# A change to a kernel

A Trainium2 kernel in Tile for eight cores. Each change is traced through the code before it is run; then its result is given, and at the end why.

## The inputs

From the reference program:

~~~python
kernel_name = 'mk_audio_tower_d1_tok_audfeat1024_r4_1b0c00'
~~~

The reference program's inputs, by name, type and shape, before any split over the cores:

~~~text
x: bfloat16 [16, 375, 256]
L0_tok_W: bfloat16 [256, 768]
L0_tok_b: bfloat16 [256]
L0_attn_Wi: bfloat16 [768, 256]
L0_attn_conv_w: bfloat16 [384, 1, 4]
L0_attn_conv_b: bfloat16 [384]
L0_attn_Wg: bfloat16 [768, 384]
L0_attn_bg: bfloat16 [768]
L0_attn_forget_base: bfloat16 [384]
L0_attn_Wo: bfloat16 [256, 384]
L0_ffn_w1: bfloat16 [1024, 256]
L0_ffn_b1: bfloat16 [1024]
L0_ffn_w2: bfloat16 [256, 1024]
L0_ffn_b2: bfloat16 [256]
~~~

## The kernel

This version passes the check below.

~~~python
from concourse import mybir, bass
from concourse.masks import make_identity
from concourse.replica_groups import get_cc_xor_peer_info
A = mybir.ActivationFunctionType
O = mybir.AluOpType
BF = mybir.dt.bfloat16
F = mybir.dt.float32
U16 = mybir.dt.uint16
ET = mybir.EngineType
NT = 369
TP = 123
def input_shard_spec():
    return {"x": (("core_a", "core_b", "hbm"), None, None)}
def kernel(tc, ins, outs):
    nc = tc.nc
    act, dve, pool, pe, sp = nc.scalar, nc.vector, nc.gpsimd, nc.tensor, nc.sync
    x = ins["x"][:, :, :].rearrange("b t f -> (b t) f")
    out_view = outs[0][:, :, :].rearrange("(r b) (j p) f -> b j p r f", r=8, p=TP)
    with (
        tc.tile_pool(name="p", bufs=1) as p,
        tc.tile_pool(name="w", bufs=4) as wk,
        tc.tile_pool(name="ps", bufs=1, space=bass.MemoryType.PSUM) as ps_pool,
        tc.manual_schedule(),
    ):
        warm = p.tile([128, 256], BF, name="warm")
        dve.memset(warm[:], 0.0)
        ident = p.tile([128, 128], BF, name="ident")
        make_identity(nc, ident[:])
        xT = [p.tile([128, 2, 384], BF, name=f"xT{b}") for b in range(2)]
        xoff = [0, 9]
        WT = p.tile([128, 6, 256], BF, name="WT")
        WiT = p.tile([128, 2, 768], BF, name="WiT")
        WgT = p.tile([128, 3, 768], BF, name="WgT")
        WoT = p.tile([128, 3, 256], BF, name="WoT")
        w1T = p.tile([128, 2, 1024], BF, name="w1T")
        w2T = p.tile([128, 8, 256], BF, name="w2T")
        sp.dma_start_transpose(xT[0][:], x[0:384, :])
        sp.dma_start_transpose(WT[:], ins["L0_tok_W"][:, :])
        rows = p.tile([20, 128], BF, name="rows")
        sp.dma_start(out=rows[14:20, :], in_=ins["L0_attn_bg"][:].rearrange("(c p) -> c p", p=128))
        sp.dma_start_transpose(xT[1][:], x[366:750, :])
        sp.dma_start_transpose(WiT[:], ins["L0_attn_Wi"][:, :])
        sp.dma_start_transpose(WgT[:], ins["L0_attn_Wg"][:, :])
        cw = p.tile([128, 3, 4], BF, name="cw")
        act.dma_start(out=cw[:], in_=ins["L0_attn_conv_w"][:, :, :].rearrange("(c p) o k -> p c (o k)", p=128))
        act.dma_start(out=rows[3:6, :], in_=ins["L0_attn_forget_base"][:].rearrange("(c p) -> c p", p=128))
        act.dma_start(out=rows[0:3, :], in_=ins["L0_attn_conv_b"][:].rearrange("(c p) -> c p", p=128))
        act.dma_start(out=rows[6:14, :], in_=ins["L0_ffn_b1"][:].rearrange("(c p) -> c p", p=128))
        tokb = p.tile([128, 256], BF, name="tokb")
        pool.memset(tokb[:], 0.0)
        act.dma_start(out=tokb[0:1], in_=ins["L0_tok_b"][:].unsqueeze(0))
        act.preload_act_table_set("natural_log_exp_and_others")
        bgr = p.tile([128, 768], BF, name="bgr")
        pool.memset(bgr[:], 0.0)
        b2bc = p.tile([128, 256], BF, name="b2bc")
        sp.dma_start(out=bgr[0:1], in_=ins["L0_attn_bg"][:].unsqueeze(0))
        sp.dma_start_transpose(w1T[:], ins["L0_ffn_w1"][:, :])
        sp.dma_start_transpose(w2T[:], ins["L0_ffn_w2"][:, :])
        sp.dma_start_transpose(WoT[:], ins["L0_attn_Wo"][:, :])
        sp.dma_start(out=b2bc[:], in_=ins["L0_ffn_b2"][:].partition_broadcast(128))
        ones = p.tile([128, NT], BF, name="ones")
        dve.memset(ones[:], 1.0)
        mhalf3 = p.tile([128, 3], F, name="mhalf3")
        dve.memset(mhalf3[:], -0.5)
        mhalf = p.tile([128, 1], F, name="mhalf")
        dve.memset(mhalf[:], -0.5)
        c1 = p.tile([128, 1], F, name="c1")
        dve.memset(c1[:], 1.0 + 1e-6)
        one = p.tile([128, 1], F, name="one")
        dve.memset(one[:], 1.0)
        o256 = p.tile([128, 128], BF, name="o256")
        dve.memset(o256[:], 1.0 / 256)
        o1024 = p.tile([128, 128], BF, name="o1024")
        dve.memset(o1024[:], 1.0 / 1024)
        gu = [p.tile([128, 3, 372], BF, name=f"gu{b}") for b in range(2)]
        for b in range(2):
            pool.memset(gu[b][:, :, 0:3], 0.0)
        h1 = [p.tile([TP, 3, 256], BF, name=f"h1_{b}") for b in range(2)]
        h2 = [p.tile([TP, 3, 256], BF, name=f"h2_{b}") for b in range(2)]
        hb = [p.tile([TP, 3, 256], F, name=f"hb_{b}") for b in range(2)]
        mine = [p.tile([TP, 3, 256], BF, name=f"mine_{b}") for b in range(2)]
        every = [[p.tile([TP, 8, 256], BF, name=f"every_{b}{j}") for j in range(3)] for b in range(2)]
        hn1T = [p.tile([128, 2, NT], BF, name=f"hn1T_{b}") for b in range(2)]
        hn2T = [p.tile([128, 2, NT], BF, name=f"hn2T_{b}") for b in range(2)]
        gg = [p.tile([128, 3, NT], BF, name=f"gg_{b}") for b in range(2)]
        uu = [p.tile([128, 3, NT], BF, name=f"uu_{b}") for b in range(2)]
        th = [p.tile([128, 3, NT], F, name=f"th_{b}") for b in range(2)]
        si = [p.tile([128, 3, NT], BF, name=f"si_{b}") for b in range(2)]
        al = [p.tile([128, 3, NT], F, name=f"al_{b}") for b in range(2)]
        a2 = [p.tile([128, 3, NT], F, name=f"a2_{b}") for b in range(2)]
        be = [p.tile([128, 3, NT], BF, name=f"be_{b}") for b in range(2)]
        xt = [p.tile([128, 3, NT], BF, name=f"xt_{b}") for b in range(2)]
        hs = [p.tile([128, 3, NT], BF, name=f"hs_{b}") for b in range(2)]
        y = [p.tile([128, 3, NT], BF, name=f"y_{b}") for b in range(2)]
        g1 = [p.tile([128, 8, NT], BF, name=f"g1_{b}") for b in range(2)]
        w1s = p.tile([128, 2, 1024], BF, name="w1s")
        w1a = p.tile([128, 2, 1024], BF, name="w1a")
        w2s = p.tile([128, 8, 256], BF, name="w2s")
        w2a = p.tile([128, 8, 256], BF, name="w2a")
        al1 = p.tile([128, 2, 512], BF, name="al1")
        al2 = p.tile([128, 256], BF, name="al2")
        cwf = p.tile([128, 3, 4], F, name="cwf")
        diag = p.tile([128, 12, 128], BF, name="diag")
        cols = p.tile([128, 20], F, name="cols")
        convb, fb, b1c = cols[:, 0:3], cols[:, 3:6], cols[:, 6:14]
        bgh = p.tile([128, 6], F, name="bgh")
        nabs = p.tile([128, 3], F, name="nabs")
        sps = p.tile([128, 3], F, name="sps")
        spl = p.tile([128, 3], F, name="spl")
        kk = p.tile([128, 3], F, name="kk")
        psum = ps_pool.tile([128, 8, 512], F, name="psum")
        ring = {"banks": [4, 5, 6, 7], "n": 0}
        def tm():
            bank = ring["banks"][ring["n"] % len(ring["banks"])]
            ring["n"] += 1
            return psum[:, bank]
        def set_ring(*banks):
            ring["banks"], ring["n"] = banks, 0
        class LN:
            mv = None
            def __init__(self, dst, res):
                self.dst = dst
                self.res = res
                self.h = tm()[0:TP, 0:256]
            def copy(self):
                act.copy(out=self.res, in_=self.h)
            def st1(self):
                self.st = wk.tile([TP, 6], F, name="st")
                dve.bn_stats(out=self.st[:], in_=self.h)
            def st2(self):
                if self.mv is None:
                    self.mv = wk.tile([TP, 2], F, name="mv")
                dve.bn_aggr(out=self.mv[:], in_=self.st[:])
            def st3(self):
                self.rs = wk.tile([TP, 1], F, name="rs")
                dve.tensor_scalar(out=self.rs[:], in0=self.mv[:, 1:2], scalar1=1e-5, scalar2=None, op0=O.add)
                pool.tensor_tensor(out=self.rs[:], in0=self.rs[:], in1=mhalf[0:TP], op=O.pow)
            def stats(self):
                self.st1()
                self.st2()
                self.st3()
            def norm(self, src=None):
                self.hn = wk.tile([TP, 256], BF, name="hn")
                dve.tensor_scalar(out=self.hn[:], in0=self.res if src is None else src, scalar1=self.mv[:, 0:1], scalar2=self.rs[:], op0=O.subtract, op1=O.mult)
            def transpose(self):
                self.pt = tm().bitcast(BF)[:, 0:248].rearrange("p (k t) -> p k t", k=2)[:, :, 0:TP]
                for k in range(2):
                    pe.transpose(self.pt[:, k], self.hn[:, 128 * k:128 * (k + 1)], ident[0:TP, 0:TP])
            def evac(self, eng=None):
                if eng is act:
                    act.copy(out=self.dst, in_=self.pt)
                else:
                    dve.tensor_copy(out=self.dst, in_=self.pt)
        def rstd(ts):
            n = len(ts)
            mv, rs = ts[0].mv3, ts[0].rs3
            j = ts[0].j
            dve.tensor_scalar(out=rs[:, j:j + n], in0=mv[:, j:j + n, 1], scalar1=1e-5, scalar2=None, op0=O.add)
            pool.tensor_tensor(out=rs[:, j:j + n], in0=rs[:, j:j + n], in1=mhalf3[0:TP, 0:n], op=O.pow)
        def share(ts):
            mv3 = wk.tile([TP, 3, 2], F, name="mv3")
            rs3 = wk.tile([TP, 3], F, name="rs3")
            for j, t in enumerate(ts):
                t.j, t.mv3, t.rs3 = j, mv3, rs3
                t.mv, t.rs = mv3[:, j], rs3[:, j:j + 1]
        def stats2(ta, tb):
            ta.st1()
            tb.st1()
            ta.st2()
            tb.st2()
            ta.st3()
            tb.st3()
        def tok(b, j):
            t = LN(hn1T[b][:, :, TP * j:TP * (j + 1)], h1[b][:, j])
            for o in range(3):
                for k in range(2):
                    s = xoff[b] + 3 * o + TP * j
                    pe.matmul(t.h, xT[b][:, k, s:s + TP], WT[:, 2 * o + k, :], start=(o == 0 and k == 0), stop=False)
            pe.matmul(t.h, ones[:, 0:TP], tokb[:], start=False, stop=True)
            return t
        def warmup(n, bank=None):
            pw = tm() if bank is None else psum[:, bank]
            for _ in range(n):
                pe.matmul(pw[:, 0:256], warm[:, 0:128], warm[:], start=True, stop=True)
        def fm(bank, *parts):
            for i, mm in enumerate(parts):
                for n, (l, r) in enumerate(mm):
                    pe.matmul(psum[:, bank + i, 0:NT], l, r, start=(n == 0), stop=(n == len(mm) - 1))
            return psum[:, bank:bank + len(parts), 0:NT]
        def mm_wi(b, c):
            return [(WiT[:, k, 128 * c:128 * (c + 1)], hn1T[b][:, k]) for k in range(2)]
        def mm_conv(b, c):
            return [(diag[:, 4 * c + k], gu[b][:, c, k:k + NT]) for k in range(4)]
        def mm_wg(b, c):
            bias = [] if b == 0 else [(bgr[:, 128 * c:128 * (c + 1)], ones[:])]
            return bias + [(WgT[:, k, 128 * c:128 * (c + 1)], uu[b][:, k]) for k in range(3)]
        def uu_evac(b, c, ps):
            dve.tensor_scalar(out=uu[b][:, c], in0=ps, scalar1=convb[:, c:c + 1], scalar2=None, op0=O.add)
        def uu_evac_act(b, c, ps):
            act.activation(out=uu[b][:, c], in_=ps, func=A.Identity, bias=convb[:, c:c + 1])
        def tanh(b, c, ps, bias=None):
            dst = th[b][:, c] if c < 3 else si[b][:, c - 3]
            if bias is None:
                act.activation(out=dst, in_=ps, func=A.Tanh, scale=0.5)
            else:
                act.activation(out=dst, in_=ps, func=A.Tanh, scale=0.5, bias=bias)
        def tanh2(b, c, ps):
            dst = th[b][:, c:c + 2] if c < 3 else si[b][:, c - 3:c - 1]
            act.activation(out=dst, in_=ps, func=A.Tanh, scale=0.5)
        def gated_u1(b):
            dve.tensor_scalar(out=si[b][:], in0=si[b][:], scalar1=1.0, scalar2=None, op0=O.add)
        def gated_u2(b):
            dve.tensor_tensor(out=si[b][:], in0=si[b][:], in1=uu[b][:], op=O.mult)
        def alpha(b, c):
            act.activation(out=al[b][:, c], in_=th[b][:, c], func=A.Exp, scale=kk[:, c:c + 1], bias=kk[:, c:c + 1])
        def alpha2(b, c, eng=pool):
            eng.tensor_tensor(out=a2[b][:, c], in0=al[b][:, c], in1=al[b][:, c], op=O.mult)
        def beta(b, c0, c1_):
            act.activation(out=be[b][:, c0:c1_], in_=a2[b][:, c0:c1_], func=A.Sqrt, scale=-1.0, bias=c1[:])
        def make_xt(b, c0, c1_):
            dve.tensor_tensor(out=xt[b][:, c0:c1_], in0=be[b][:, c0:c1_], in1=si[b][:, c0:c1_], op=O.mult)
        def scan(b, c):
            dve.tensor_tensor_scan(out=hs[b][:, c], data0=al[b][:, c], data1=xt[b][:, c], initial=0.0, op0=O.mult, op1=O.add)
        def gate(b, c, eng=dve):
            eng.tensor_tensor(out=y[b][:, c], in0=gg[b][:, c], in1=hs[b][:, c], op=O.mult)
        def wo(b, j, t=None, cs=range(3)):
            if t is None:
                t = LN(hn2T[b][:, :, TP * j:TP * (j + 1)], h2[b][:, j])
                pe.matmul(t.h, ident[0:TP, 0:TP], h1[b][:, j], start=True, stop=False)
                t.mm = None
            for c in cs:
                t.mm = pe.matmul(t.h, y[b][:, c, TP * j:TP * (j + 1)], WoT[:, c, :], start=False, stop=(c == 2))
            return t
        def ffn1(b, t0_, t1_, cs=range(8), banks=(0, 1, 2, 3)):
            n = t1_ - t0_
            for c in cs:
                ps = psum[:, banks[c % len(banks)], 0:n]
                for k in range(2):
                    pe.matmul(ps, w1s[:, k, 128 * c:128 * (c + 1)], hn2T[b][:, k, t0_:t1_], start=(k == 0), stop=(k == 1))
                act.activation(out=g1[b][:, c, t0_:t1_], in_=ps, func=A.Gelu, bias=b1c[:, c:c + 1])
        def add_b2(b, j):
            pool.tensor_tensor(out=hb[b][:, j], in0=h2[b][:, j], in1=b2bc[0:TP], op=O.add)
        def ffn2(b, j, ps, cs=range(8)):
            ps = ps[0:TP, 0:256]
            for c in cs:
                pe.matmul(ps, g1[b][:, c, TP * j:TP * (j + 1)], w2s[:, c], start=(c == 0), stop=(c == 7))
            if 7 in cs:
                return finish(b, j, ps)
        def ffn2_pair(b, j, bank, cs, end=True):
            for c in cs:
                for i in range(2):
                    pe.matmul(bank[0:TP, 256 * i:256 * i + 256], g1[b][:, c, TP * (j + i):TP * (j + i + 1)], w2s[:, c], start=(c == 0 and i == 0), stop=(c == 7 and i == 1))
            if end and 7 in cs:
                return [finish(b, j + i, bank[0:TP, 256 * i:256 * i + 256]) for i in range(2)]
        def finish(b, j, ps):
            return dve.tensor_tensor(out=mine[b][:, j], in0=ps, in1=hb[b][:, j], op=O.add)
        def sign1(dst, src):
            dve.tensor_scalar(out=dst, in0=src, scalar1=-(2.0 ** -126), scalar2=2.0 ** -126, op0=O.max, op1=O.min)
        def sign2(dst):
            dve.tensor_scalar(out=dst, in0=dst, scalar1=2.0 ** 126, scalar2=None, op0=O.mult)
        def magnitude(dst, src):
            dve.tensor_scalar(out=dst.bitcast(U16), in0=src.bitcast(U16), scalar1=0x7FFF, scalar2=None, op0=O.bitwise_and)
        def scale_w1(k, i):
            pool.tensor_tensor(out=w1s[:, k, 512 * i:512 * (i + 1)], in0=w1s[:, k, 512 * i:512 * (i + 1)], in1=al1[:, i], op=O.mult)
        def scale_w2(q):
            pool.tensor_tensor(out=w2s[:, 2 * q:2 * q + 2], in0=w2s[:, 2 * q:2 * q + 2], in1=al2[:].unsqueeze(1).to_broadcast([128, 2, 256]), op=O.mult)
        warmup(18)
        dve.tensor_copy(out=cwf[:], in_=cw[:])
        for n in range(12):
            dve.tensor_scalar(out=diag[:, n], in0=ident[:], scalar1=cwf[:, n // 4, n % 4:n % 4 + 1], scalar2=None, op0=O.mult)
        t0 = [tok(0, 0)]
        pcol = psum[:, 0].bitcast(BF)[:, 0:20]
        pe.transpose(pcol, rows[:], ident[0:20, 0:20])
        dve.tensor_copy(out=cols[:], in_=pcol)
        dve.scalar_tensor_tensor(out=nabs[:], in0=fb, scalar=-1.0, in1=fb, op0=O.mult, op1=O.min)
        act.activation(out=sps[:], in_=nabs[:], func=A.Exp)
        act.activation(out=spl[:], in_=sps[:], func=A.Ln, bias=one[:])
        t0 += [tok(0, 1), tok(0, 2)]
        t0[0].stats()
        t0[0].copy()
        t0[1].stats()
        t0[1].copy()
        t0[2].st1()
        t0[2].copy()
        act.preload_act_table_set("gelu_and_others")
        t0[0].norm()
        t0[2].st2()
        t0[1].norm()
        t0[2].st3()
        t1 = [tok(1, 0)]
        t0[0].transpose()
        t0[0].evac()
        t1[0].st1()
        t1[0].copy()
        t1.append(tok(1, 1))
        t0[2].norm()
        t0[1].transpose()
        t1[0].st2()
        t0[1].evac()
        t0[2].transpose()
        t1.append(tok(1, 2))
        t0[2].evac()
        t1[1].st1()
        t1[1].copy()
        t1[0].st3()
        t1[1].st2()
        t1[2].st1()
        t1[2].copy()
        t1[1].st3()
        dve.scalar_tensor_tensor(out=kk[:], in0=fb, scalar=0.0, in1=spl[:], op0=O.max, op1=O.add)
        ps_a = fm(0, mm_wi(0, 3), mm_wi(0, 4))
        t1[2].st2()
        dve.tensor_copy(out=gu[0][:, 0, 3:372], in_=ps_a[:, 0])
        act.copy(out=gu[0][:, 1, 3:372], in_=ps_a[:, 1])
        t1[2].st3()
        t1[0].norm()
        t1[1].norm()
        ps_b = fm(2, mm_wi(0, 5), mm_wi(0, 0))
        act.copy(out=gu[0][:, 2, 3:372], in_=ps_b[:, 0])
        act.activation(out=gg[0][:, 0], in_=ps_b[:, 1], func=A.Gelu)
        ps_c = fm(0, mm_wi(0, 1), mm_wi(0, 2))
        act.activation(out=gg[0][:, 1:3], in_=ps_c, func=A.Gelu)
        set_ring(6, 7, 5)
        t1[2].norm()
        dve.tensor_scalar(out=kk[:], in0=kk[:], scalar1=-4.0, scalar2=None, op0=O.mult)
        dve.tensor_scalar(out=bgh[:], in0=cols[:, 14:20], scalar1=0.5, scalar2=None, op0=O.mult)
        for j in range(3):
            t1[j].transpose()
            t1[j].evac()
        ps_a = fm(2, mm_conv(0, 0), mm_conv(0, 1))
        magnitude(w1a[:], w1T[:])
        uu_evac(0, 0, ps_a[:, 0])
        sign1(w1s[:], w1T[:])
        uu_evac_act(0, 1, ps_a[:, 1])
        act.preload_act_table_set("exp_and_others")
        ps_b = fm(4, mm_conv(0, 2))
        uu_evac(0, 2, ps_b[:, 0])
        ps_a = fm(0, mm_wi(1, 3), mm_wi(1, 4))
        ps_b = fm(6, mm_wi(1, 5))
        act.copy(out=gu[1][:, 0, 3:372], in_=ps_a[:, 0])
        dve.tensor_copy(out=gu[1][:, 1, 3:372], in_=ps_a[:, 1])
        dve.tensor_copy(out=gu[1][:, 2, 3:372], in_=ps_b[:, 0])
        pool.tensor_scalar(out=WoT[:], in0=WoT[:], scalar1=0.5, scalar2=None, op0=O.mult)
        ps_a = fm(2, mm_wg(0, 0), mm_wg(0, 1))
        ps_b = fm(5, mm_wg(0, 2))
        ps_c = fm(0, mm_conv(1, 0))
        tanh(0, 0, ps_a[:, 0], bgh[:, 0:1])
        tanh(0, 1, ps_a[:, 1], bgh[:, 1:2])
        alpha(0, 0)
        alpha2(0, 0)
        tanh(0, 2, ps_b[:, 0], bgh[:, 2:3])
        alpha(0, 1)
        alpha2(0, 1)
        alpha(0, 2)
        alpha2(0, 2)
        sign2(w1s[:])
        magnitude(w2a[:], w2T[:])
        def alpha1(i):
            ps = psum[:, (2, 5)[i]]
            for k in range(2):
                pe.matmul(ps, o256[:], w1a[:, k, 512 * i:512 * (i + 1)], start=(k == 0), stop=(k == 1))
            return ps
        def scale_w1s(i, ps):
            dve.tensor_copy(out=al1[:, i], in_=ps)
            scale_w1(0, i)
            scale_w1(1, i)
        uu_evac(1, 0, ps_c[:, 0])
        scale_w1s(0, alpha1(0))
        ps_a = fm(6, mm_wg(0, 3), mm_wg(0, 4))
        tanh(0, 3, ps_a[:, 0], bgh[:, 3:4])
        tanh(0, 4, ps_a[:, 1], bgh[:, 4:5])
        ps_a = fm(4, mm_wg(0, 5))
        tanh(0, 5, ps_a[:, 0], bgh[:, 5:6])
        act.preload_act_table_set("sqrt_and_others")
        beta(0, 0, 1)
        beta(0, 1, 3)
        act.preload_act_table_set("exp_and_others")
        sign1(w2s[:], w2T[:])
        sign2(w2s[:])
        ps_c = fm(1, mm_conv(1, 1))
        gated_u1(0)
        uu_evac(1, 1, ps_c[:, 0])
        ps_c = fm(0, mm_conv(1, 2))
        ps_d = alpha1(1)
        uu_evac(1, 2, ps_c[:, 0])
        gated_u2(0)
        make_xt(0, 0, 1)
        scale_w1s(1, ps_d)
        ps_a = fm(0, mm_wg(1, 0), mm_wg(1, 1))
        ps_b = fm(7, mm_wg(1, 2))
        ps_c = fm(5, mm_wg(1, 3), mm_wg(1, 4))
        ps_d = fm(4, mm_wg(1, 5))
        tanh2(1, 0, ps_a)
        tanh(1, 2, ps_b[:, 0])
        for c in range(3):
            alpha(1, c)
        tanh2(1, 3, ps_c)
        tanh(1, 5, ps_d[:, 0])
        act.preload_act_table_set("sqrt_and_others")
        scan(0, 0)
        make_xt(0, 1, 3)
        gate(0, 0)
        scan(0, 1)
        gate(0, 1)
        scan(0, 2)
        alpha2(1, 0)
        alpha2(1, 1)
        gate(0, 2)
        set_ring(2, 0, 1)
        t0 = [wo(0, j, None, range(2)) for j in range(3)]
        for j in range(3):
            wo(0, j, t0[j], [2])
        wo0_last = t0[2].mm
        pal2 = psum[:, 5]
        for k in range(8):
            pe.matmul(pal2[:, 0:256], o1024[:], w2a[:, k], start=(k == 0), stop=(k == 7))
        warmup(9, 6)
        alpha2(1, 2, dve)
        share(t0)
        t0[0].st1()
        t0[1].st1()
        t0[0].st2()
        t0[1].st2()
        rstd(t0[0:2])
        t0[2].st1()
        dve.tensor_copy(out=al2[:], in_=pal2[:, 0:256])
        t0[2].st2()
        gated_u1(1)
        rstd(t0[2:3])
        for q in range(4):
            scale_w2(q)
        beta(1, 0, 1)
        beta(1, 1, 3)
        act.preload_act_table_set("gelu_and_others")
        set_ring(4, 3, 4)
        t0[0].norm(t0[0].h)
        t0[0].transpose()
        t0[1].norm(t0[1].h)
        t0[0].evac()
        ps_a = fm(7, mm_wi(1, 0))
        act.activation(out=gg[1][:, 0], in_=ps_a[:, 0], func=A.Gelu)
        t0[1].transpose()
        t0[2].norm(t0[2].h)
        t0[1].evac()
        fm(5, mm_wi(1, 1))
        t0[2].transpose()
        t0[2].evac()
        fm(6, mm_wi(1, 2))
        act.activation(out=gg[1][:, 1:3], in_=psum[:, 5:7, 0:NT], func=A.Gelu)
        gated_u2(1)
        make_xt(1, 0, 1)
        scan(1, 0)
        make_xt(1, 1, 3)
        scan(1, 1)
        gate(1, 0)
        scan(1, 2)
        gate(1, 1)
        gate(1, 2)
        with tc.collective(replica_groups=[list(range(8))], shared_outs=[e[:] for ev in every for e in ev], sems=6) as cc:
            tc.add_manual_dep(
                cc.barrier_signals[0], wo0_last.ins.name,
                mybir.DependencyInfo(mybir.DependencyClass.Sync, mybir.DependencyReason.DATA),
                reason="ready once the weights' transposes are done")
            def out0(k):
                ffn2_pair(0, 0, psum[:, 6], [k])
            def out0b(k):
                ffn2(0, 2, psum[:, 5], [k])
            def hidden(b, c, t0_, t1_, bank, col):
                for k in range(2):
                    pe.matmul(psum[:, bank, col:col + t1_ - t0_], w1s[:, k, 128 * c:128 * (c + 1)], hn2T[b][:, k, t0_:t1_], start=(k == 0), stop=(k == 1))
            def gelu(b, c, t0_, t1_, bank):
                act.activation(out=g1[b][:, c, t0_:t1_], in_=psum[:, bank, 0:t1_ - t0_], func=A.Gelu, bias=b1c[:, c:c + 1])
            def hidden0(c):
                bank = (4, 3, 7, 5, 4, 3, 7, 4)[c]
                hidden(0, c, 0, NT, bank, 0)
                gelu(0, c, 0, NT, bank)
            for c in range(2):
                hidden0(c)
            for j in range(3):
                t0[j].copy()
                add_b2(0, j)
            for c in range(2, 5):
                hidden0(c)
            out0(0)
            set_ring(2, 0, 1)
            t1 = [wo(1, j, None, []) for j in range(3)]
            hidden0(5)
            out0(1)
            for j in range(3):
                wo(1, j, t1[j], [0])
            hidden0(6)
            for j in range(3):
                wo(1, j, t1[j], [1, 2])
            share(t1)
            t1[0].st1()
            t1[1].st1()
            t1[0].copy()
            t1[0].st2()
            t1[1].st2()
            rstd(t1[0:2])
            t1[2].st1()
            t1[2].st2()
            rstd(t1[2:3])
            hidden0(7)
            t1[1].copy()
            t1[2].copy()
            out0(2)
            out0b(0)
            out0b(1)
            out0b(2)
            out0(3)
            out0b(3)
            out0(4)
            out0b(4)
            out0(5)
            set_ring(2, 0, 1)
            T2 = 2 * TP
            bank1 = (7, 3, 4, 1, 6, 5, 7, 3)
            t1[0].norm()
            t1[0].transpose()
            out0b(5)
            t1[1].norm()
            t1[0].evac()
            t1[1].transpose()
            out0(6)
            t1[2].norm()
            t1[1].evac()
            for c in range(3):
                hidden(1, c, 0, TP, bank1[c], 0)
            t1[2].transpose()
            t1[2].evac()
            ffn2_pair(0, 0, psum[:, 6], [7], False)
            finish(0, 0, psum[0:TP, 6, 0:256])
            finish(0, 1, psum[0:TP, 6, 256:512])
            for c in range(3):
                hidden(1, c, TP, T2, bank1[c], TP)
                gelu(1, c, 0, T2, bank1[c])
            out0b(6)
            out0b(7)
            for j in range(3):
                add_b2(1, j)
            def hidden1(c):
                hidden(1, c, 0, T2, bank1[c], 0)
                gelu(1, c, 0, T2, bank1[c])
            def hidden2(c):
                bank = (4, 6, 5, 7, 3, 4, 6, 5)[c]
                hidden(1, c, T2, NT, bank, 0)
                gelu(1, c, T2, NT, bank)
            def out1(j, *cs):
                ffn2(1, j, psum[:, (2, 0, 1)[j]], cs)
            hidden1(3)
            for c in range(4, 8):
                hidden1(c)
                out1(0, c - 4)
            hidden2(0)
            out1(0, 4, 5)
            hidden2(1)
            out1(0, 6, 7)
            for c in range(2, 6):
                hidden2(c)
                out1(1, c - 2)
            for c in range(6, 8):
                hidden2(c)
                out1(1, 2 * c - 8, 2 * c - 7)
            out1(2, *range(8))
            pieces = [[(0, 0)], [(0, 1)], [(0, 2)], [(1, 0)], [(1, 1)], [(1, 2)]]
            for arm in tc.SwitchCoreId([ET.Pool, ET.SP], n=512):
                r = arm.logical % 8
                if r == 0:
                    cc.wait_entry_barrier(synchronizes=[every[0][0][:]])
                    n = sum(get_cc_xor_peer_info(arm.logical ^ q, q, node_id_4=arm.node_id_4).peer_dma_mask.bit_count() for q in range(1, 8))
                    for i, piece in enumerate(pieces):
                        for b, j in piece:
                            sp.dma_start(out=out_view[b, j][:, 0:1], in_=mine[b][:, j].unsqueeze(1))
                        cc.wait_inc(cc.sems[i], n * len(piece), acquire=[every[b][j][:] for b, j in piece])
                        for b, j in piece:
                            sp.dma_start(out=out_view[b, j][:, 1:8], in_=every[b][j][:, 1:8])
                else:
                    pi = get_cc_xor_peer_info(arm.logical, r, node_id_4=arm.node_id_4)
                    for i, piece in enumerate(pieces):
                        for b, j in piece:
                            cc.remote_dma(every[b][j][:, r], mine[b][:, j], remote_sem=cc.sems[i], pid=pi.peer_pid, routing_id=pi.peer_routing_id, dma_engine_mask=pi.peer_dma_mask)
~~~

## The check

Each version is built for the chip and then run in the instruction-level simulator with its race detector on. The run must end, and the outputs must be finite and agree with the reference within bounds. A version can fail by a data race, a semaphore race, a deadlock, NaN or inf, wrong values, a read of memory that it has not written, or a refusal by the build. The simulator fills memory that was never written with NaN and refuses most reads of bytes that still belong to an earlier tile. Tile gives a tile its slot at its first write; tiles of one tag take their slots in the order in which the code first writes them, while other ready work may be reordered; a deadlock over slots is found when the kernel is built.

## Change 1, to the kernel above

~~~diff
--- before.py
+++ after.py
@@ -436,17 +436,16 @@
         t0[0].norm(t0[0].h)
         t0[0].transpose()
         t0[1].norm(t0[1].h)
-        t0[0].evac()
+        t0[0].evac(act)
         ps_a = fm(7, mm_wi(1, 0))
+        t0[1].transpose()
+        t0[1].evac(act)
+        t0[2].norm(t0[2].h)
+        fm(5, mm_wi(1, 1))
+        fm(6, mm_wi(1, 2))
+        t0[2].transpose()
+        t0[2].evac(act)
         act.activation(out=gg[1][:, 0], in_=ps_a[:, 0], func=A.Gelu)
-        t0[1].transpose()
-        t0[2].norm(t0[2].h)
-        t0[1].evac()
-        fm(5, mm_wi(1, 1))
-        t0[2].transpose()
-        t0[2].evac()
-        fm(6, mm_wi(1, 2))
-        act.activation(out=gg[1][:, 1:3], in_=psum[:, 5:7, 0:NT], func=A.Gelu)
         gated_u2(1)
         make_xt(1, 0, 1)
         scan(1, 0)
@@ -476,6 +475,7 @@
                 gelu(0, c, 0, NT, bank)
             for c in range(2):
                 hidden0(c)
+            act.activation(out=gg[1][:, 1:3], in_=psum[:, 5:7, 0:NT], func=A.Gelu)
             for j in range(3):
                 t0[j].copy()
                 add_b2(0, j)
@@ -486,9 +486,12 @@
             t1 = [wo(1, j, None, []) for j in range(3)]
             hidden0(5)
             out0(1)
+            hidden0(6)
             for j in range(3):
                 wo(1, j, t1[j], [0])
-            hidden0(6)
+            out0b(0)
+            out0b(1)
+            out0(2)
             for j in range(3):
                 wo(1, j, t1[j], [1, 2])
             share(t1)
@@ -504,21 +507,18 @@
             hidden0(7)
             t1[1].copy()
             t1[2].copy()
-            out0(2)
-            out0b(0)
-            out0b(1)
             out0b(2)
             out0(3)
             out0b(3)
             out0(4)
             out0b(4)
             out0(5)
+            out0b(5)
             set_ring(2, 0, 1)
             T2 = 2 * TP
             bank1 = (7, 3, 4, 1, 6, 5, 7, 3)
             t1[0].norm()
             t1[0].transpose()
-            out0b(5)
             t1[1].norm()
             t1[0].evac()
             t1[1].transpose()
~~~

### Trace

1. The diff, in order.
 - Hunk 1: the three `t0[j].evac()` calls become `evac(act)`. `t0[1].transpose()`, `t0[2].norm`, `fm(5, mm_wi(1, 1))` and `fm(6, mm_wi(1, 2))` move; the hunk's transposes and `fm` calls touch banks 4, 3, 4 (ring) and 7, 5, 6. The gelu of bank 7 into `gg[1][:, 0]` moves after the evacuations. The gelu of banks 5 and 6 into `gg[1][:, 1:3]` is removed here.
 - Hunk 2: that gelu reappears inside the collective block, after `hidden0(0)` and `hidden0(1)`.
 - Hunk 3: `hidden0(6)` (bank 7) moves before the first `wo(1, j, t1[j], [0])` loop. `out0b(0)`, `out0b(1)` (bank 5) and `out0(2)` (bank 6) move before the second loop.
 - Hunk 4: those three are removed from their old place, and `out0b(5)` moves before `set_ring(2, 0, 1)`.
 No semaphore, pool tag or shape changes.

2. Evacuation on the scalar engine. `act.copy(out=self.dst, in_=self.pt)` reads PSUM as bf16 and writes SBUF `hn2T[0]`. The Trainium skill's PSUM page lets ScalarE read any dtype at a multiple of its element size, so the operand is legal. The copy sits after `act.preload_act_table_set("gelu_and_others")`, and copy is a filler function of every table set. Closed.

3. Ring banks. `set_ring(4, 3, 4)` gives transposes 0, 1, 2 banks 4, 3, 4. Does transpose 2 overwrite bank 4 before it is read? `t0[0].evac(act)` is written before `t0[2].transpose()`, so the tracked write-after-read holds it back. `hidden0(0)` takes bank 4 after `t0[2].evac(act)`, and `hidden0(1)` takes bank 3 after `t0[1].evac(act)`. Closed.

4. Banks 5 and 6 with the later gelu. `fm(5, ...)` and `fm(6, ...)` fill them. `hidden0(0)` and `hidden0(1)` use 4 and 3, then the gelu reads `psum[:, 5:7, 0:NT]`. The next writer of bank 5 is `hidden0(3)` and of bank 6 is `out0(0)`, both later in the code. The source of the gelu is intact.

5. Destination of that gelu. Who reads `gg[1][:, 1:3]`, and when? The readers are `gate(1, 1)` and `gate(1, 2)`: `eng.tensor_tensor(out=y[b][:, c], in0=gg[b][:, c], in1=hs[b][:, c], op=O.mult)`. The unchanged lines following hunk 1 are `scan(1, 0)`, `make_xt(1, 1, 3)`, `scan(1, 1)`, `gate(1, 0)`, `scan(1, 2)`, `gate(1, 1)`, `gate(1, 2)`, and only then `with tc.collective(...)`. The relocated gelu is inside that block, so both gates now precede it in program order.

6. Does anything else write those columns earlier? The writes to `gg` are `gg[0][:, 0]`, `gg[0][:, 1:3]`, `gg[1][:, 0]` and the relocated `gg[1][:, 1:3]`. No memset covers `gg[1]`. Its tile comes from pool `p` with `bufs=1` under its own name `gg_1`, so no earlier tile filled it. `gate(1, 0)` finds column 0 written by the gelu of bank 7; `gate(1, 1)` and `gate(1, 2)` find columns 1 and 2 never written.

7. Can scheduling restore the order? The dependency follows the traced order: a read followed by a write is write-after-read, so the gelu is made to wait for the gates. The block is also under `tc.manual_schedule()`. Hence no schedule lets the gates see the gelu result, and this is an ordered early read, not a race. The values read are the NaN fill; `y[1][:, 1:3]` would then enter `wo(1, j, t1[j], [1, 2])` and reach `mine[1]`.

8. Hunk 3 and 4 banks. `hidden0(6)` on bank 7 follows the gelu of `hidden0(2)`, which read bank 7. `out0b(0)` starts bank 5 after the gelu of `hidden0(3)` has read it, and needs only `g1[0][:, 0]`. `out0(2)` continues bank 6 after `out0(0)` and `out0(1)`, needing `g1[0][:, 2]`. The `wo` groups live in banks 2, 0, 1. `out0b` keeps order 0 to 7, with `start` only at 0. Each open group keeps its own bank, so no `first_mm` clears another's bits.

9. Forecast. Banks, rings and engines hold. The certain fault is `gate(1, 1)` reading `gg[1][:, 1]` ahead of its only writer. NaN downstream is the consequence; the read of unwritten memory comes first.

Verdict before the run: it reads memory that it has not written, or goes out of bounds (chance of passing: 3 in 100).

### Result

The version read memory that it had not written, or went out of bounds.

~~~text
concourse.bass_interp.WorkerFailure: Worker process crashed during simulation: 1 (exit code 1), 2 (exit code 1), 3 (exit code 1), 4 (exit code 1), 5 (exit code 1), 6 (exit code 1), 7 (exit code 1), 8 (exit code 1)
Worker 1 raised RuntimeError: Attempt to read data for sbuf tensor gg_1_181 (id: 49) accessed memory that's uninitialized
(The other workers' errors are in this exception's `raised`, and on stderr.)
~~~

## Trying a fix

Step 5 already found this fault. The message names `gg_1_181`, the tile `gg[1]`: `gate(1, 1)` and `gate(1, 2)` read its columns 1 and 2 before the relocated gelu. Moving both gates behind that gelu keeps the deferral; they still precede `wo(1, j, t1[j], [1, 2])`.

~~~diff
--- before.py
+++ after.py
@@ -454,6 +454,4 @@
         gate(1, 0)
         scan(1, 2)
-        gate(1, 1)
-        gate(1, 2)
         with tc.collective(replica_groups=[list(range(8))], shared_outs=[e[:] for ev in every for e in ev], sems=6) as cc:
             tc.add_manual_dep(
@@ -477,4 +475,6 @@
                 hidden0(c)
             act.activation(out=gg[1][:, 1:3], in_=psum[:, 5:7, 0:NT], func=A.Gelu)
+            gate(1, 1)
+            gate(1, 2)
             for j in range(3):
                 t0[j].copy()
~~~

Both gates now follow their only writer, and `scan(1, 1)` and `scan(1, 2)` have filled `hs[1]` before them. Neither the gelu nor the work written ahead of it depends on the gates or on anything written behind them, so the vector queue cannot block it in a cycle. No bank, slot or semaphore count changes. The remaining risk is a second fault in the moved groups on banks 5 and 6; their starts and readers hold when followed through the code. Chance of passing: 92 in 100.

The patched version passed the check.

The run confirms that the two gates behind their writer cure the early read, and that the moved lines of all four hunks pass together; no run tested a hunk alone, and the patched version was not run on a chip. The patch adds no more order than the data needs. It gives up only the early place of the two gates, whose products now wait for the deferred gelu. The printed code shows no other reader to move.

## Why change 1 failed

Tile takes dependencies from the order of the code, so a reader waits only for writes that stand before it; a write placed later has to wait for the reader instead. Before the change, the gelu of banks 5 and 6 stood ahead of `gate(1, 1)` and `gate(1, 2)`, and that order alone protected them, since no memset fills the tile. The change put it after both.

A chip would be harmed too: the gates would multiply whatever bytes SBUF held, and the product feeds `mine[1]`.

The trace in hindsight. Steps 5 and 6 decided it, by listing every writer of `gg` and placing the two gates before the moved one.

Step 8 is false where it says "Each open group keeps its own bank": `ffn2_pair` holds two groups open in bank 6, in columns 0 to 255 and 256 to 511. Its conclusion still holds, because `start=(c == 0 and i == 0)` sets the flag only on the first matmul of the pair, so the second group's first matmul does not clear the first group's bits.

Step 7's NaN path into `mine[1]` was not run, because the simulator stopped at the read. The doubts about banks 3 to 7, the scalar-engine evacuations and the reordered `out0` and `out0b` calls close in the simulator: the patched version keeps those lines and passed.

To carry over. When a producer is moved later, list every reader that needs the value it writes and check that each still follows it in the code, since Tile orders by that sequence.
